# Second-half reuse of the split w13 weights through a DRAM copy, with the low-rank terms moved first in some product groups

A Trainium2 kernel in raw Bass, reviewed for correctness before it was run.

## The reference

~~~python
import numpy as np
import jax
import jax.numpy as jnp
def _softmax(x, axis=-1):
    return jax.nn.softmax(x, axis=axis)
def _gelu(x):
    return jax.nn.gelu(x, approximate=True)
def _silu(x):
    return jax.nn.silu(x)
def _sigmoid(x):
    return jax.nn.sigmoid(x)
def _layernorm(x, axis=-1, eps=1e-05):
    m = jnp.mean(x, axis=axis, keepdims=True)
    v = jnp.var(x, axis=axis, keepdims=True)
    return (x - m) / jnp.sqrt(v + eps)
def _scatter_add(tgt, idx, src, axis=0):
    return tgt.at[idx].add(src)
def _segment_sum(src, seg, n):
    return jax.ops.segment_sum(src, seg, n)
kernel_name = 'mk_seq_postln_d1_jaxref_r4_c45933'
def setup_inputs(seed: int=0):
    np.random.seed(seed)
    _w = jnp.asarray
    def _L0_attn_setup():
        import jax, jax.numpy as jnp
        import numpy as np
        K_FACTOR = 0.5
        key = jax.random.key(seed)
        k1, k2, k3, k4 = jax.random.split(key, 4)
        B, S, H, I = (1, 512, 1024, 2752)
        x = jax.random.normal(k1, (B, S, H), dtype=jnp.float32)
        w_gate = jax.random.normal(k2, (I, H), dtype=jnp.float32) * 0.02
        w_up = jax.random.normal(k3, (I, H), dtype=jnp.float32) * 0.02
        w_down = jax.random.normal(k4, (H, I), dtype=jnp.float32) * 0.02
        return {'x': x, 'w_gate': w_gate, 'w_up': w_up, 'w_down': w_down}
    _L0_attn_in = _L0_attn_setup()
    def _L0_ffn_setup():
        import jax, jax.numpy as jnp
        import numpy as np
        LORA_SCALING = 1.0 / 2.0
        def _qlora_linear(x, wq, A, B):
            w = jnp.tile(wq, (1, 4))
            base = x @ w.T
            lora = x @ A.T @ B.T
            return base + lora * LORA_SCALING
        key = jax.random.key(seed)
        ks = jax.random.split(key, 10)
        d, h, r = (1024, 2752, 2)
        return {'x': jax.random.normal(ks[0], (16, 1, d), dtype=jnp.float32), 'w1q': jax.random.normal(ks[1], (h, d // 4), dtype=jnp.float32) * 0.02, 'a1': jax.random.normal(ks[2], (r, d), dtype=jnp.float32) * 0.02, 'b1': jax.random.normal(ks[3], (h, r), dtype=jnp.float32) * 0.02, 'w3q': jax.random.normal(ks[4], (h, d // 4), dtype=jnp.float32) * 0.02, 'a3': jax.random.normal(ks[5], (r, d), dtype=jnp.float32) * 0.02, 'b3': jax.random.normal(ks[6], (h, r), dtype=jnp.float32) * 0.02, 'w2q': jax.random.normal(ks[7], (d, h // 4), dtype=jnp.float32) * 0.02, 'a2': jax.random.normal(ks[8], (r, h), dtype=jnp.float32) * 0.02, 'b2': jax.random.normal(ks[9], (d, r), dtype=jnp.float32) * 0.02}
    _L0_ffn_in = _L0_ffn_setup()
    _d = {'L0_attn_x': _L0_attn_in['x'], 'L0_attn_w_gate': _L0_attn_in['w_gate'], 'L0_attn_w_up': _L0_attn_in['w_up'], 'L0_attn_w_down': _L0_attn_in['w_down'], 'L0_ffn_w1q': _L0_ffn_in['w1q'], 'L0_ffn_a1': _L0_ffn_in['a1'], 'L0_ffn_b1': _L0_ffn_in['b1'], 'L0_ffn_w3q': _L0_ffn_in['w3q'], 'L0_ffn_a3': _L0_ffn_in['a3'], 'L0_ffn_b3': _L0_ffn_in['b3'], 'L0_ffn_w2q': _L0_ffn_in['w2q'], 'L0_ffn_a2': _L0_ffn_in['a2'], 'L0_ffn_b2': _L0_ffn_in['b2']}
    _x0 = _d['L0_attn_x']
    _d['L0_attn_x'] = jax.random.normal(jax.random.fold_in(jax.random.key(seed), 1), (2, 1024, 1024), dtype=_x0.dtype)
    del _x0
    return _d
def reference(L0_attn_x, L0_attn_w_gate, L0_attn_w_up, L0_attn_w_down, L0_ffn_w1q, L0_ffn_a1, L0_ffn_b1, L0_ffn_w3q, L0_ffn_a3, L0_ffn_b3, L0_ffn_w2q, L0_ffn_a2, L0_ffn_b2):
    def _L0_attn_ref(x, w_gate, w_up, w_down):
        import jax, jax.numpy as jnp
        import numpy as np
        K_FACTOR = 0.5
        s = jax.nn.silu(jnp.einsum('bsh,ih->bsi', x, w_gate))
        B, S, I = s.shape
        k = int(K_FACTOR * I)
        _, idx = jax.lax.top_k(-jnp.abs(s), k)
        flat = s.reshape(B * S, I)
        rows = jnp.arange(B * S)[:, None]
        flat = flat.at[rows, idx.reshape(B * S, k)].set(0.0)
        s = flat.reshape(B, S, I)
        s = s * jnp.einsum('bsh,ih->bsi', x, w_up)
        return jnp.einsum('bsi,hi->bsh', s, w_down)
    def _L0_ffn_ref(x, w1q, a1, b1, w3q, a3, b3, w2q, a2, b2):
        import jax, jax.numpy as jnp
        import numpy as np
        LORA_SCALING = 1.0 / 2.0
        def _qlora_linear(x, wq, A, B):
            w = jnp.tile(wq, (1, 4))
            base = x @ w.T
            lora = x @ A.T @ B.T
            return base + lora * LORA_SCALING
        gate = jax.nn.silu(_qlora_linear(x, w1q, a1, b1))
        up = _qlora_linear(x, w3q, a3, b3)
        return _qlora_linear(gate * up, w2q, a2, b2)
    x = L0_attn_x
    x = _layernorm(x + _L0_attn_ref(x, L0_attn_w_gate, L0_attn_w_up, L0_attn_w_down), axis=-1)
    x = _layernorm(x + _L0_ffn_ref(x, L0_ffn_w1q, L0_ffn_a1, L0_ffn_b1, L0_ffn_w3q, L0_ffn_a3, L0_ffn_b3, L0_ffn_w2q, L0_ffn_a2, L0_ffn_b2), axis=-1)
    return x
_drawn_inputs = setup_inputs
def setup_inputs(seed=0):
    import zlib
    import numpy as np
    out = dict(_drawn_inputs(seed))
    spreads = {}
    factors = {'L0_ffn_a1': 8.0,
     'L0_ffn_b1': 8.0,
     'L0_ffn_a3': 8.0,
     'L0_ffn_b3': 8.0,
     'L0_ffn_a2': 8.0,
     'L0_ffn_b2': 8.0}
    for name, (base, spread) in spreads.items():
        noise = np.random.default_rng([zlib.crc32(name.encode()), seed]).standard_normal(out[name].shape)
        drawn = base * np.exp(spread * noise) if base else spread * noise
        out[name] = jnp.asarray(drawn.astype(out[name].dtype))
    for name, factor in factors.items():
        out[name] = (out[name] * factor).astype(out[name].dtype)
    return out
~~~

## The kernel before

This version passed the check below.

Parts that the change does not touch are left out, as marked.

~~~python
from contextlib import ExitStack
import concourse.bass as bass
from concourse import mybir
F32 = mybir.dt.float32
F32R = mybir.dt.float32r
I8 = mybir.dt.int8
I32 = mybir.dt.int32
ALU = mybir.AluOpType
ACT = mybir.ActivationFunctionType
AX = mybir.AxisListType
P = 128
TOK, H, I = 2048, 1024, 2752
TB = 512
NB = TOK // TB
NT = TB // P
KH = H // P
CW = 512
WIDTHS = (CW, CW, CW, CW, 384, 320)
NJ = len(WIDTHS)
FIRST = [sum(WIDTHS[:j]) for j in range(NJ)]
assert sum(WIDTHS) == I
EW = 344
KEEP_FROM = I // 2
NC = -(-I // P)
TAIL = I - (NC - 1) * P
SQ = 32
GROUPS = P // SQ
RING = 5
SETS = [list(range(FIRST[j] // P, -(-(FIRST[j] + WIDTHS[j]) // P))) for j in range(NJ)]
ROUNDS = 6
BIG = 1.0e30
EPS = 1e-5
NG = NJ * KH
ND = 2 * NC
Y_ROWS = NT * H // TB
YC = NC - Y_ROWS
J_Y = next(j for j in range(NJ) if SETS[j][-1] >= YC)
J_ORDER = list(range(J_Y, NJ)) + list(range(J_Y - 1, -1, -1))
D_ORDER = [c for j in J_ORDER for c in SETS[j][::-1]]
Y_USED = 2 * (NC - SETS[J_Y][0])
assert TAIL == P // 2 and sorted(D_ORDER) == list(range(NC))
J_LAST = [J_Y - 1] + [j for j in J_ORDER if j != J_Y - 1]
D_LAST = [c for j in J_LAST for c in SETS[j][::-1]]
Y_USED_LAST = Y_USED + 2 * len(SETS[J_Y - 1])
XF_BANKS = ((4, 6, 5), (2, 3, 7), (5, 6, 7))
FOLDED = [(0, 0), (0, 1), (1, 0), (1, 1), (0, 2), (1, 2), (2, 0), (2, 1), (2, 2)]
Q4 = 4
HQ = H // Q4
KQ = HQ // P
IQ = I // Q4
CQ = -(-IQ // P)
LASTQ = IQ - (CQ - 1) * P
PAIR = 2 * LASTQ
R = 2
LORA = 0.5
STEPS = (CQ - 1) * Q4 + Q4 // 2
IB = (CQ - 1) * Q4 * P + Q4 // 2 * PAIR
T2 = PAIR
LR = T2 + R
assert T2 % 32 == 0 and LR <= P
NW2 = 2 * CQ
UP = 32
QUAD = (0, UP, 2 * UP, 3 * UP)
LX = QUAD[-1] + 3 * R
PAIRS = STEPS // 2
FOLDS = 2 * CQ
SENT_0 = (16, 20, 24, 32, 36, 43)
CAST_0 = (21, 25, 29, 37, 41, 47)
A_AT, A_LAST = (8, 11, 12, 13), (6, 8, 10, 12)
TOKENS_AT, TOKENS_LAST = (14, 15, 21, 24), (13, 14, 24, 28)
STORE_AT, STORE_LAST = (19, 22, 30, 31), (22, 25, 30, 35)
# ... lines 72 to 90 left out
LAST_D = down_at(NB - 1)
USED2 = LAST_D + ND
def rows_of(c):
    return P if c < CQ - 1 else PAIR
def rows2_of(c):
    return P if c < CQ - 1 else LR
def steps_of(c):
    return Q4 if c < CQ - 1 else Q4 // 2
def number(h, p, bb):
    return 2 * PAIRS * h + 2 * p + bb
def ends(p):
    return p % 2 == 1 or p == PAIRS - 1
def place(m):
    c = m // Q4
    return c, m - Q4 * c, rows_of(c)
class Steps:
    def __init__(self, eng, sem):
# ... lines 108 to 115 left out
        self.done()
        self.eng.sem_inc(passed, 1)
    def loop(self, i, per):
        self.outer.append((self.base, self.n))
        self.base, self.n = self.base + self.n + i * per, 0
    def end(self, per, count):
        assert self.n == per, (self.n, per)
        base, n = self.outer.pop()
        self.base, self.n = base, n + per * count
def program(nc, xT, xtok, wg, wu, wd, w13, w2, a13, arow, a2, b1, b3, out):
    x1 = nc.dram_tensor("x1", (NB, P, NT, H), F32, kind="Internal").ap()
    folded = nc.dram_tensor("folded", (3, P, NT * HQ), F32, kind="Internal").ap()
    turning = nc.dram_tensor("turning", (NB, NJ, P, NT * CW), F32, kind="Internal").ap()
    with ExitStack() as ctx:
        def sem(name):
            return ctx.enter_context(nc.semaphore(name))
        room = 212600
        arena = ctx.enter_context(nc.sbuf_tensor("arena", [P, room], I8))
        start = nc.sbuf_base - room if nc.sbuf_base >= room else 0
        at = {"next": start}
        def sb(name, shape, dt, size, offset=None):
            n = size
            for d in shape[1:]:
                n *= d
            o = at["next"] if offset is None else offset
            if offset is None:
                at["next"] = -(-(o + n) // 32) * 32
                assert at["next"] <= start + room, (name, at["next"] - start)
            at[name] = o
            return nc.alloc_sbuf_tensor_at(name, shape, dt, offset=o)
        v = sb("v", [P, NT, I], F32, 4)
        hTh = sb("hTh", [P, NC * TB], F32R, 4)
        hTl = sb("hTl", [P, NC * TB], F32R, 4)
        squares = sb("squares", [P, NC * TB], F32, 4, offset=at["hTh"])
        landed = sb("landed", [P, NC * TB], F32, 4, offset=at["hTl"])
        s0 = sb("s0", [P, NT * I], F32, 4, offset=at["hTh"])
        w0 = sb("w0", [P, NT * I], F32, 4, offset=at["hTl"])
        xTh = sb("xTh", [P, KH, TB], F32R, 4)
        xTl = sb("xTl", [P, KH, TB], F32R, 4)
        wh = sb("wh", [P, RING * CW], F32R, 4)
        wl = sb("wl", [P, RING * CW], F32R, 4)
        x_in_place = sb("x_in_place", [P, KH, TB], F32, 4, offset=at["xTl"])
        w_in_place = sb("w_in_place", [P, RING * CW], F32, 4, offset=at["wl"])
        sgn = sb("sgn", [P, NT, I], I8, 1)
        junkd = sb("junkd", [P, I], I8, 1)
        junka = sb("junka", [P, I // 2], I8, 1)
        ident = sb("ident", [P, P], F32, 4)
        y = sb("y", [P, NT, H], F32, 4, offset=at["hTh"] + YC * TB * 4)
        scr = sb("scr", [P, I // 2], F32, 4)
        mags = sb("mags", [P, NT, NJ], F32, 4)
# ... lines 166 to 190 left out
        assert at["junkd"] + 4 * H <= at["ident"]
        junkx = sb("junkx", [P, H], I8, 1, offset=at["scr"] + 4 * H)
        assert at["scr"] + 5 * H <= at["mags"]
        over = {"at": at["v"]}
        def put(name, shape, dt):
# ... lines 196 to 199 left out
            over["at"] = -(-(o + n) // 32) * 32
            return sb(name, shape, dt, 4, offset=o)
        w2h = put("w2h", [P, CQ, H], F32R)
        b13 = put("b13", [P, IB], F32R)
        a13s = put("a13s", [P, KH, LX], F32)
        a2raw = put("a2raw", [P, STEPS, R], F32)
# ... lines 206 to 210 left out
        w2l = put("w2l", [P, CQ, H], F32R)
        w2_in_place = sb("w2_in_place", [P, CQ, H], F32, 4, offset=at["w2l"])
        xa = put("xa", [P, 2, H], F32)
        assert over["at"] <= at["wh"]
        over["at"] = at["hTh"]
        xsh = put("xsh", [P, 2, KQ, TB], F32R)
        xsl = put("xsl", [P, 2, KQ, TB], F32R)
        lx = put("lx", [P, 2, TB], F32R)
        acc = put("acc", [P, 2, R, TB], F32)
        assert over["at"] <= at["y"]
        over["at"] = at["hTl"]
        hq0h = put("hq0h", [P, CQ, TB], F32R)
        hq0l = put("hq0l", [P, CQ, TB], F32R)
        hq1h = put("hq1h", [P, CQ, TB], F32R)
        w13l = put("w13l", [P, 2, 2, 512], F32R)
        assert over["at"] <= at["xTh"]
        over["at"] = at["wh"]
        hq1l = put("hq1l", [P, CQ, TB], F32R)
        w13h = put("w13h", [P, 2, 2, 512], F32R)
        assert over["at"] <= at["sgn"]
        hqh, hql = (hq0h, hq1h), (hq0l, hq1l)
        fold = (sb("fold0", [P, CQ, TB], F32, 4, offset=at["hq0l"]), sb("fold1", [P, CQ, TB], F32, 4, offset=at["hq1l"]))
        w13_in_place = sb("w13_in_place", [P, 2, 2, 512], F32, 4, offset=at["w13l"])
        ya = (sb("ya0", [P, 2, H], F32, 4, offset=at["w13l"]), sb("ya1", [P, 2, H], F32, 4, offset=at["w13h"]))
        over["at"] = at["sgn"]
        x1T = put("x1T", [P, 2, KH, P], F32)
        xf = put("xf", [P, KQ, P], F32)
        rep2 = put("rep2", [P, NT, P], F32)
        assert over["at"] <= at["ident"]
        over["at"] = at["sgn"]
        sg = put("sg", [P, 2, TB], F32)
        h2 = put("h2", [P, 2, TB], F32)
        over["at"] = at["sgn"]
        braw = put("braw", [P, IB], F32)
        assert over["at"] <= at["ident"]
        over["at"] = at["scr"]
        rest = put("rest", [P, TB], F32)
        sel = put("sel", [P, R, LR], F32)
        assert over["at"] <= at["mags"]
        halves = sb("halves", [P, KH // 2, P], F32, 4, offset=at["rest"])
        def down_done(name, h):
            c = (at[name] - at[h]) // (TB * 4)
# ... lines 253 to 256 left out
        psum = ctx.enter_context(nc.psum_tensor("banks", [P, 8, 512], F32))
        banks = [psum[:, i, :] for i in range(8)]
        raw_in = [sem(f"raw_in{i}") for i in range(RING)]
        w13_in = [[sem(f"w13_in{i}{w}") for w in range(2)] for i in range(2)]
        x_raw = [sem(f"x_raw{i}") for i in range(KH)]
        x_hi, x_lo = sem("x_hi"), sem("x_lo")
# ... lines 263 to 268 left out
        squares_done, t_hi, t_lo = sem("squares_done"), sem("t_hi"), sem("t_lo")
        t_out = sem("t_out")
        t_in = [sem(f"t_in{i}") for i in range(2)]
        d_done, d_evac = sem("d_done"), sem("d_evac")
        probe, signs = sem("probe"), sem("signs")
        flag_ready = sem("flag_ready")
        x_in, ve_ready, rstd_ready, nb_ready, norm_done, x1_out = (
            sem("x_in"), sem("ve_ready"), sem("rstd_ready"), sem("nb_ready"), sem("norm_done"), sem("x1_out"))
        xa_in = [sem(f"xa_in{i}") for i in range(2)]
        small_in, b_zero, b_in, b_ready, sel_ready = (
            sem("small_in"), sem("b_zero"), sem("b_in"), sem("b_ready"), sem("sel_ready"))
        l_fold = sem("l_fold")
        w13_hi, w13_lo, w13_used = sem("w13_hi"), sem("w13_lo"), sem("w13_used")
        x1t_done, x1t_ready, t1_done, l_ready = sem("x1t_done"), sem("x1t_ready"), sem("t1_done"), sem("l_ready")
        gg_done, uu_done, s_done, h_done, f_done = (
            sem("gg_done"), sem("uu_done"), sem("s_done"), sem("h_done"), sem("f_done"))
        xs_ready = sem("xs_ready")
        a_in, tok_done, xf_out, xf_in = sem("a_in"), sem("tok_done"), sem("xf_out"), sem("xf_in")
        xt_in = [sem(f"xt_in{i}") for i in range(2)]
        rep_ready, xf_turned, xs0_hi, xs0_ready = sem("rep_ready"), sem("xf_turned"), sem("xs0_hi"), sem("xs0_ready")
        acc_ready, t2_done, t2_ready = sem("acc_ready"), sem("t2_done"), sem("t2_ready")
        qh_done, ql_done, e_done, e_evac, out_done = (
            sem("qh_done"), sem("ql_done"), sem("e_done"), sem("e_evac"), sem("out_done"))
        y_in = [sem(f"y_in{i}") for i in range(2)]
        passed_dve, passed_pool, passed_pe, passed_sp = (
            sem("passed_dve"), sem("passed_pool"), sem("passed_pe"), sem("passed_sp"))
        exact_s = sem("exact_s")
        consts, dve_s, act_s, pool_s = sem("consts"), sem("dve_s"), sem("act_s"), sem("pool_s")
        block = ctx.enter_context(nc.Block())
        FRONT, BACK = slice(0, NT - 1), slice(NT - 1, NT)
        def ring(n, cols=CW):
            return slice(n % RING * CW, n % RING * CW + cols)
        J_A = next(j for j in range(NJ) if FIRST[j] + width(j) > I - H)
        def in_chunk(j, t):
            o = NT * FIRST[j] + t * width(j)
            return slice(o, o + width(j))
        def cols(j):
            return slice(FIRST[j], FIRST[j] + width(j))
        def h_part(h, j, g):
            n = len(SETS[j]) * P
# ... lines 309 to 315 left out
        def _(sp):
            def load(n, src, cols):
                if n >= RING:
                    sp.wait_ge(pe_used, n - RING + 1)
                sp.sem_inc(passed_sp, 1)
                sp.dma_start(w_in_place[:, ring(n, cols)], src).then_inc(raw_in[n % RING], 16)
            def load_gu(w, base, i):
# ... lines 323 to 417 left out
            def load_xa(b, t):
                sp.wait_ge(x1_out, 16 * NT * (b + 1))
                sp.sem_inc(passed_sp, 1)
                if t < 2:
                    sp.wait_ge(xf_turned, (6, 9)[t])
                else:
                    sp.wait_ge(x1t_done, t - 1)
                sp.sem_inc(passed_sp, 1)
                sp.dma_start(xa[:, (t + 1) % 2, :], x1[b, :, t, :]).then_inc(xa_in[t % 2], 16)
            def load_xf(b):
                sp.wait_ge(xf_out, 16 * NT * (b + 1))
                sp.sem_inc(passed_sp, 1)
                if b == 2:
                    sp.wait_ge(xf_turned, 2)
                    sp.sem_inc(passed_sp, 1)
                sp.dma_start(xa[:, b % 2, :], folded[b, :, :]).then_inc(xf_in, 16)
            def load_13(h, p):
                n = PAIRS * h + p
                if n >= 2:
                    sp.wait_ge(w13_used, n - 1)
                else:
                    sp.wait_ge(pe_used, LAST_D + Y_USED_LAST)
                if h and p < 2:
                    sp.sem_inc(passed_sp, 1)
                    sp.wait_ge(out_done, 16 * NT * (2 * h - 1))
                for w in range(2):
                    sp.sem_inc(passed_sp, 1)
                    sp.dma_start(w13_in_place[:, n % 2, w, :], w13[p, w, :, :]).then_inc(w13_in[n % 2][w], 16)
            def load_y(b):
                if b % 2 == 0:
                    sp.wait_ge(w13_used, PAIRS * (b // 2 + 1))
                    sp.sem_inc(passed_sp, 1)
                    for i in range(2):
                        sp.dma_start(ya[i][:, :, :], x1[b, :, 2 * i:2 * i + 2, :]).then_inc(y_in[0], 16)
                else:
                    if b == 1:
                        sp.wait_ge(x1_out, 16 * NT * NB)
                    else:
                        sp.wait_ge(out_done, 16 * NT * (b - 1))
                    sp.sem_inc(passed_sp, 1)
                    sp.dma_start(y[:, :, :], x1[b, :, :, :]).then_inc(y_in[1], 16)
            for d in range(ND):
                load_d(NB - 1, d)
# ... lines 461 to 464 left out
                if 5 <= d < 5 + 2 * NW2 and d % 2:
                    load_w2((d - 5) // 2)
                if 12 <= d < 18:
                    load_b((d - 12) // 2, d % 2)
                if d == 18:
                    load_small()
                if d in (33, 35):
                    load_xf((d - 33) // 2)
                if d == 34:
                    x_tiles(NB - 1)
            for p in range(2):
                load_13(0, p)
            for h in range(2):
                for p in range(2, PAIRS):
                    load_13(h, p)
                    if h == 0 and p == PAIRS - 2:
                        load_xf(2)
                    if h and p == PAIRS - 2:
                        load_y(3)
                load_y(2 * h)
                if h == 0:
                    load_xa(3, 0)
                    load_y(1)
                    for t in range(1, NT):
                        load_xa(3, t)
                    for p in range(2):
                        load_13(1, p)
            sp.wait_ge(out_done, 16 * NT * NB)
        @block.gpsimd
        def _(pool):
            nc.gpsimd.memset(ident[:], 0.0).then_inc(pool_s, 1)
            pool.wait_ge(pool_s, 1)
            nc.gpsimd.affine_select(out=ident[:], in_=ident[:], compare_op=ALU.not_equal, fill=1.0, base=0,
                                    pattern=[[-1, P]], channel_multiplier=1).then_inc(consts, 1)
            nc.gpsimd.iota(iota8[:], pattern=[[1, 8]], base=0, channel_multiplier=0,
                           allow_small_or_imprecise_dtypes=True).then_inc(consts, 1)
            nc.gpsimd.memset(mhalf[:], -0.5).then_inc(pool_s, 1)
            pool.wait_ge(pool_s, 2)
# ... lines 503 to 526 left out
            def low_gate(b):
                for i in range(NG):
# ... lines 529 to 531 left out
                    if b == 1 and KH <= i < KH + NT:
                        gate_times_up(NJ - 1, i - KH)
            def inv_std(n, whole=slice(0, NT)):
                pool.wait_ge(ve_ready, n + 1)
                nc.gpsimd.tensor_tensor(rstd[:, whole], ve[:, whole], mhalf[:, whole], ALU.pow).then_inc(rstd_ready, 1)
# ... lines 537 to 550 left out
            for d in range(ND):
                low_d(NB - 1, d)
                if d >= ND - NW2:
                    e = d - (ND - NW2)
                    c, sl, rows = e // 2, slice((e % 2) * 512, (e % 2 + 1) * 512), rows2_of(e // 2)
                    pool.wait_ge(w2_hi, e + 1)
                    less(w2h[0:rows, c, sl], w2l[0:rows, c, sl], w2_in_place[0:rows, c, sl], w2_lo)
            def low_13(h, p):
                n = PAIRS * h + p
                for w in range(2):
                    pool.wait_ge(w13_hi, 2 * n + w + 1)
                    less(w13h[:, n % 2, w, :], w13l[:, n % 2, w, :], w13_in_place[:, n % 2, w, :], w13_lo)
            def low_q(h, c, bb):
                rows = rows_of(c)
                pool.wait_ge(qh_done, FOLDS * h + 2 * c + bb + 1)
                nc.gpsimd.tensor_tensor(hql[bb][0:rows, c, :], fold[bb][0:rows, c, :], hqh[bb][0:rows, c, :].bitcast(F32),
                                        ALU.subtract).then_inc(ql_done, 1)
            def pairs(h):
                for p in range(PAIRS):
                    if p < PAIRS - 1:
                        low_13(h, p + 1)
                    if p and ends(p - 1):
                        low_q(h, (p - 1) // 2, 1)
                    if ends(p):
                        low_q(h, p // 2, 0)
                low_q(h, CQ - 1, 1)
            low_13(0, 0)
            pairs(0)
            inv_std(NB - 1)
            inv_std(NB)
            low_13(1, 0)
            inv_std(NB + 1)
            pairs(1)
            inv_std(NB + 2)
            inv_std(2 * NB - 1, FRONT)
            inv_std(2 * NB, BACK)
        @block.scalar
        def _(act):
            st = Steps(act, act_s)
            def high(landed, count, hi, piece):
                act.wait_ge(landed, count)
                nc.scalar.copy(hi, piece).then_inc(hi_done, 1)
            def high_ring(n, cols):
# ... lines 594 to 601 left out
            def evac(b, j):
                if b >= 2 and j == J_A:
                    act.wait_ge(tok_done, NT * (b - 1))
                for t in range(NT):
# ... lines 606 to 611 left out
                    dst = s0[:, in_chunk(j, t)] if b == 0 else v[:, t, cols(j)]
                    nc.scalar.activation(dst, banks[2 * t + j % 2][:, 0:width(j)], ACT.Silu).then_inc(g_freed, 1)
            def gate(b):
                for j in range(NJ):
# ... lines 616 to 668 left out
            def copy_u(j):
                for t in range(NT):
                    if t < NT - 1:
                        act.wait_ge(u_done, 3 * j + t + 1)
                    else:
                        act.wait_ge(pe_used, up_at(0) + KH * (j + 1))
                    nc.scalar.copy(w0[:, in_chunk(j, t)], banks[2 * t + j % 2][:, 0:width(j)]).then_inc(u0_copied, 1)
            def up_0(i):
                high_gu(up_at(0), i)
# ... lines 678 to 717 left out
            for d in range(ND):
                high_d(NB - 1, d)
                turned(NB - 1, NG + d)
                if d == 32:
                    act.wait_ge(tok_done, 3 * NT)
                    act.wait_ge(b_in, 16 * 12)
                    nc.scalar.mul(b13[0:LX, :], braw[0:LX, :], LORA).then_inc(b_ready, 1)
                if d >= ND - NW2 - 2 and d < ND - 2:
                    e = d - (ND - NW2 - 2)
                    c, sl, rows = e // 2, slice((e % 2) * 512, (e % 2 + 1) * 512), rows2_of(e // 2)
                    act.wait_ge(w2_raw[e], 16)
                    nc.scalar.copy(w2h[0:rows, c, sl], w2_in_place[0:rows, c, sl]).then_inc(w2_hi, 1)
            def high_13(h, p):
                n = PAIRS * h + p
                for w in range(2):
                    act.wait_ge(w13_in[n % 2][w], 16 * (n // 2 + 1))
                    if n == 0 and w == 0:
                        act.wait_ge(pe_used, USED2)
                    nc.scalar.copy(w13h[:, n % 2, w, :], w13_in_place[:, n % 2, w, :]).then_inc(w13_hi, 1)
            def high_xf(b, k):
                act.wait_ge(xf_turned, FOLDED.index((b, k)) + 1)
                nc.scalar.copy(xsh[:, b % 2, k, :], banks[XF_BANKS[b][k]]).then_inc(xs0_hi, 1)
            def turned_x(i):
                act.wait_ge(x1t_done, i + 1)
                if i >= 2:
                    act.wait_ge(t1_done, i - 1)
                    act.wait_ge(l_fold, i - 1)
                for n in range(2):
                    nc.scalar.copy(x1T[:, i % 2, 4 * n:4 * n + 4, :].rearrange("p k t -> p (k t)"), banks[5 + n])\
                        .then_inc(x1t_ready, 1)
            def high_q(h, c, bb):
                rows = rows_of(c)
                act.wait_ge(f_done, FOLDS * h + 2 * c + bb + 1)
                nc.scalar.copy(hqh[bb][0:rows, c, :], fold[bb][0:rows, c, :]).then_inc(qh_done, 1)
            def pairs(h):
                for p in range(PAIRS):
                    if p < PAIRS - 1:
                        high_13(h, p + 1)
                    rows = rows_of(p // 2)
                    for bb in range(2):
                        s = number(h, p, bb)
                        if p == bb == 0:
                            if h == 0:
                                act.wait_ge(b_ready, 2)
                            else:
                                act.wait_ge(l_fold, NT)
                        act.wait_ge(gg_done, 2 * (s + 1))
                        if s:
                            act.wait_ge(h_done, s)
                        nc.scalar.activation(sg[0:rows, :, :], psum[0:rows, 4 * (s % 2):4 * (s % 2) + 2, :], ACT.Silu)\
                            .then_inc(s_done, 1)
                        if bb == 1 and ends(p):
                            high_q(h, p // 2, 0)
# ... lines 771 to 777 left out
            def second(b):
                if b == 0:
                    for k in range(KQ):
                        high_xf(2, k)
                    act.wait_ge(nb_ready, NB)
                    for t in range(NT):
                        norm_x1(NB - 1, t)
                for t in range(NT):
                    if b == 1:
                        turned_x(t)
                    if b % 2 and t < 2:
                        if t == 0:
                            act.wait_ge(nb_ready, NB + b)
                        norm_out(b - 1, 2 * t)
                        norm_out(b - 1, 2 * t + 1)
                if b == 1:
                    high_13(1, 0)
            high_13(0, 0)
            for b in range(2):
                for k in range(KQ):
                    high_xf(b, k)
            pairs(0)
            second(0)
            second(1)
            pairs(1)
            second(2)
            second(3)
            for n, tiles in ((2 * NB - 1, range(NT - 1)), (2 * NB, (NT - 1,))):
                act.wait_ge(nb_ready, n + 1)
# ... lines 807 to 809 left out
        def _(dve):
            st = Steps(dve, dve_s)
            es = Steps(dve, exact_s)
            EXACT = 2 + 31 * (5 + NT) + NT + 1 + NT * (1 + 7 * (I // EW))
            V = nc.vector
# ... lines 815 to 865 left out
            def search(b):
# ... lines 867 to 895 left out
                Q = I // 2
# ... lines 897 to 983 left out
            def take_down(b1, n):
                dve.wait_ge(x_in, 16 * (b1 + 1))
                for t in range(NT):
# ... lines 987 to 990 left out
                    s = y[:, t, n * 512:(n + 1) * 512]
                    V.tensor_tensor(s, banks[2 * t + n][:, :], s, ALU.add).then_inc(d_evac, 1)
                dve.wait_ge(d_evac, 8 * b1 + 4 * (n + 1))
            def norm_sums(n, tile, tiles=range(NT), whole=slice(0, NT)):
                for t in tiles:
                    for i in range(2):
# ... lines 997 to 999 left out
                if tiles[-1] == whole.stop - 1:
# ... lines 1001 to 1004 left out
                    V.tensor_scalar(ve[:, whole], mv[:, whole, 1], EPS, None, ALU.add).then_inc(ve_ready, 1)
            def norm_bias(n, whole=slice(0, NT)):
                dve.wait_ge(rstd_ready, n + 1)
                V.scalar_tensor_tensor(out=nbias[:, whole], in0=mv[:, whole, 0], scalar=-1.0, in1=rstd[:, whole], op0=ALU.mult,
# ... lines 1009 to 1017 left out
            def take_up(b):
                masked(b, 0)
                for j in range(NJ):
                    for t in range(NT):
# ... lines 1022 to 1025 left out
                        else:
                            dve.wait_ge(pe_used, up_at(b) + KH * (j + 1))
                        V.tensor_tensor(s, banks[2 * t + j % 2][:, 0:width(j)], s, ALU.mult).then_inc(u_freed, 1)
                    turn(b, j)
                    if j < NJ - 1:
# ... lines 1031 to 1138 left out
            def fold_x(b, t):
                i = t
                dve.wait_ge(x1t_ready, 2 * (i + 1))
                if t == 0:
                    dve.wait_ge(uu_done, 4 * PAIRS)
                if i:
                    dve.wait_ge(xs_ready, i)
# ... lines 1146 to 1168 left out
            def pair(h, p, bb):
                s, c, rows = number(h, p, bb), p // 2, rows_of(p // 2)
                st.done()
                dve.wait_ge(uu_done, 2 * (s + 1))
                dve.wait_ge(s_done, s + 1)
                V.tensor_tensor(h2[0:rows, :, :], psum[0:rows, 4 * (s % 2) + 2:4 * (s % 2) + 4, :], sg[0:rows, :, :], ALU.mult)\
                    .then_inc(h_done, 1)
                dve.wait_ge(h_done, s + 1)
                total = fold[bb][0:rows, c, :]
                if p % 2 == 0:
# ... lines 1179 to 1201 left out
            def low_rank_h(b):
# ... lines 1203 to 1208 left out
                st.done()
                V.tensor_tensor(lo, banks[4][T2:LR, :], hi.bitcast(F32), ALU.subtract).then_inc(t2_ready, 1)
            def take_out(b, t):
                if t == 0:
                    dve.wait_ge(y_in[b % 2], (32, 16)[b % 2] * (b // 2 + 1))
                for n in range(2):
                    dve.wait_ge(e_done, 2 * NT * b + 2 * t + n + 1)
                    s = y_tile(b, t)[:, n * 512:(n + 1) * 512]
                    V.tensor_tensor(s, banks[2 * (t % 2) + n][:, :], s, ALU.add).then_inc(e_evac, 1)
            def pairs(h):
                for p in range(PAIRS):
# ... lines 1220 to 1258 left out
        def _(pe):
            pe.wait_ge(consts, 2)
            def three(dst, ah, al, bh, bl, start, stop):
                nc.tensor.matmul(dst, ah, bh, start=start, stop=False)
                nc.tensor.matmul(dst, ah, bl, start=False, stop=False)
                return nc.tensor.matmul(dst, al, bh, start=False, stop=stop)
            def chunk(b, base, j, done, first_waits, takes_x=False):
                for i in range(KH):
                    n = base + KH * j + i
# ... lines 1268 to 1349 left out
            def turn_folded(b, k):
# ... lines 1351 to 1353 left out
                else:
                    pe.wait_ge(h_done, 2 * PAIRS)
                pe.sem_inc(passed_pe, 1)
                if k < KQ:
                    pe.wait_ge(xf_in, 16 * (b + 1))
                else:
                    pe.wait_ge(rep_ready, 6 * (b + 1) if b == 2 else 12)
                for t in range(NT):
                    if k < KQ:
                        src = xa[:, b % 2, t * HQ + k * P:t * HQ + (k + 1) * P]
                    else:
                        src = rep[:, b, t, :] if b < 2 else rep2[:, t, :]
                    ins = nc.tensor.transpose(banks[bank][:, t * P:(t + 1) * P], src, ident[:, :])
                ins.then_inc(xf_turned, 1)
            def turn_x(i):
                pe.wait_ge(xa_in[i % 2], 16 * (i // 2 + 1))
                if i == 0:
                    pe.wait_ge(xs0_ready, 3 * KQ)
                else:
                    pe.wait_ge(x1t_ready, 2 * i)
                for k in range(KH):
                    ins = nc.tensor.transpose(banks[5 + k // 4][:, (k % 4) * P:(k % 4 + 1) * P],
                                              xa[:, (i + 1) % 2, k * P:(k + 1) * P], ident[:, :])
                ins.then_inc(x1t_done, 1)
            def low_rank(i):
                t = i
                pe.wait_ge(x1t_ready, 2 * (i + 1))
                pe.sem_inc(passed_pe, 1)
                if t == 0:
                    pe.wait_ge(l_ready, 3)
                    pe.sem_inc(passed_pe, 1)
                for k in range(KH):
                    ins = nc.tensor.matmul(banks[7][0:LX, t * P:(t + 1) * P], a13s[:, k, :], x1T[:, i % 2, k, :],
                                           start=k == 0, stop=k == KH - 1)
                ins.then_inc(t1_done, 1)
            def pair(h, p, bb):
                s, c, rows, n = number(h, p, bb), p // 2, rows_of(p // 2), PAIRS * h + p
                if p == 0 and h == 0:
                    pe.wait_ge(xs0_ready, KQ * (bb + 1))
                    if bb == 0:
                        pe.wait_ge(d_evac, 8 * NB)
                    else:
                        pe.wait_ge(l_ready, 2)
                    pe.sem_inc(passed_pe, 1)
                elif p == 0:
                    if bb == 0:
                        pe.wait_ge(xs0_ready, 3 * KQ)
                        pe.wait_ge(l_ready, 3)
                    else:
                        pe.wait_ge(xs_ready, NT)
                    pe.sem_inc(passed_pe, 1)
                    pe.wait_ge(x1t_ready, 2 * NT)
                    if bb:
                        pe.wait_ge(t2_ready, 2)
                    pe.sem_inc(passed_pe, 1)
                xh, xl = xsh[:, bb, :, :], xsl[:, bb, :, :]
                for w in range(2):
                    if bb == 0:
                        pe.wait_ge(w13_lo, 2 * n + w + 1)
                        pe.sem_inc(passed_pe, 1)
                    if p:
                        pe.wait_ge((s_done, h_done)[w], s - 1)
                        pe.sem_inc(passed_pe, 1)
                    for i in range(2):
                        if h and p == bb == 0:
                            pe.wait_ge(e_evac, 4 * NT - 3 + 2 * w + i)
                            pe.sem_inc(passed_pe, 1)
                        if h and p == 0 and bb == w == i == 1:
                            pe.wait_ge(l_ready, 4)
                            pe.sem_inc(passed_pe, 1)
                        if h == p == bb == i == 0 and w == 1:
                            pe.wait_ge(xs0_ready, 2 * KQ)
                            pe.sem_inc(passed_pe, 1)
                        dst = banks[4 * (s % 2) + 2 * w + i][0:rows, :]
                        for k in range(KQ):
                            mm = slice(k * 256 + i * P, k * 256 + i * P + rows)
                            ins = three(dst, w13h[:, n % 2, w, mm], w13l[:, n % 2, w, mm], xh[:, k, :], xl[:, k, :],
                                        k == 0, False)
                if bb == 1:
                    ins.then_inc(w13_used, 1)
                if h == p == bb == 0:
                    pe.wait_ge(l_ready, 1)
                    pe.sem_inc(passed_pe, 1)
                for i in range(2):
                    mm = slice((2 * p + i) * P, (2 * p + i) * P + rows) if p < PAIRS - 1 else \
                        slice(2 * p * P + i * rows, 2 * p * P + (i + 1) * rows)
                    for w, done in enumerate((gg_done, uu_done)):
                        p0 = QUAD[2 * i + w]
                        nc.tensor.matmul(banks[4 * (s % 2) + 2 * w + i][0:rows, :], b13[p0:p0 + 3 * R, mm],
                                         lx[p0:p0 + 3 * R, bb, :], start=False, stop=True).then_inc(done, 1)
            def low_rank_h(b):
                pe.wait_ge(acc_ready, b + 1)
                pe.sem_inc(passed_pe, 1)
                if b % 2 == 0:
                    pe.wait_ge(s_done, number(b // 2, PAIRS - 1, 1) + 1)
                else:
                    pe.wait_ge(t2_ready, b)
                pe.sem_inc(passed_pe, 1)
                for r in range(R):
                    ins = nc.tensor.matmul(banks[4][0:LR, :], sel[:, r, :], acc[:, b % 2, r, :], start=r == 0, stop=r == R - 1)
                ins.then_inc(t2_done, 1)
            def down_2(b):
                h, bb = b // 2, b % 2
                def bank_waits(t):
                    if bb == 0 and t < 2:
                        pe.wait_ge(h_done, number(h, PAIRS - 1, 0) + 1)
                    else:
                        pe.wait_ge(e_evac, 2 * (NT * b + t - 1))
                    pe.sem_inc(passed_pe, 1)
                def product(t, n, c):
                    rows, w, tt = rows2_of(c), slice(n * 512, (n + 1) * 512), slice(t * P, (t + 1) * P)
                    ins = three(banks[2 * (t % 2) + n][:, :], hqh[bb][0:rows, c, tt], hql[bb][0:rows, c, tt], w2h[0:rows, c, w],
                                w2l[0:rows, c, w], c == 0, c == CQ - 1)
                    if c == CQ - 1:
# ... lines 1468 to 1471 left out
                def turn_next(t):
                    if b == 0 and t == 0:
                        for k in range(KQ + 1):
                            turn_folded(2, k)
                    if b == 1:
# ... lines 1477 to 1481 left out
                pe.wait_ge(ql_done, FOLDS * h + 2 * (CQ - 1) + bb)
                pe.sem_inc(passed_pe, 1)
                all_but_last(0, 0)
                all_but_last(0, 1)
# ... lines 1486 to 1520 left out
def kernel(L0_attn_x, L0_attn_w_gate, L0_attn_w_up, L0_attn_w_down, L0_ffn_w1q, L0_ffn_a1, L0_ffn_b1, L0_ffn_w3q,
# ... lines 1522 to 1576 left out
    aps = [nc.dram_tensor(n, a.shape, F32, kind="ExternalInput").ap() for n, a in arrays.items()]
    o = nc.dram_tensor("out_y", (NB, P, NT, H), F32, kind="ExternalOutput").ap()
# ... lines 1579 to 1583 left out
~~~

## The change

The first half splits each w13 piece into its float32r high and low parts on the Scalar and Pool engines. This version stores both parts to a new DRAM tensor `split13` and has the second half load them straight into `w13h` and `w13l`, so neither engine repeats the split. The semaphore `w13_used` goes away and its waits move to `uu_done`. In the second half, odd-numbered steps after the first pair issue their low-rank matmuls before the main ones, so the gate banks finish before the up products are issued.

~~~diff
--- before.py
+++ after.py
@@ -124,8 +124,9 @@
         self.base, self.n = base, n + per * count
 def program(nc, xT, xtok, wg, wu, wd, w13, w2, a13, arow, a2, b1, b3, out):
     x1 = nc.dram_tensor("x1", (NB, P, NT, H), F32, kind="Internal").ap()
     folded = nc.dram_tensor("folded", (3, P, NT * HQ), F32, kind="Internal").ap()
+    split13 = nc.dram_tensor("split13", (PAIRS, 2, 2, P, 512), F32, kind="Internal").ap()
     turning = nc.dram_tensor("turning", (NB, NJ, P, NT * CW), F32, kind="Internal").ap()
     with ExitStack() as ctx:
         def sem(name):
             return ctx.enter_context(nc.semaphore(name))
@@ -230,8 +231,9 @@
         assert over["at"] <= at["sgn"]
         hqh, hql = (hq0h, hq1h), (hq0l, hq1l)
         fold = (sb("fold0", [P, CQ, TB], F32, 4, offset=at["hq0l"]), sb("fold1", [P, CQ, TB], F32, 4, offset=at["hq1l"]))
         w13_in_place = sb("w13_in_place", [P, 2, 2, 512], F32, 4, offset=at["w13l"])
+        w13_high = sb("w13_high", [P, 2, 2, 512], F32, 4, offset=at["w13h"])
         ya = (sb("ya0", [P, 2, H], F32, 4, offset=at["w13l"]), sb("ya1", [P, 2, H], F32, 4, offset=at["w13h"]))
         over["at"] = at["sgn"]
         x1T = put("x1T", [P, 2, KH, P], F32)
         xf = put("xf", [P, KQ, P], F32)
@@ -277,9 +279,10 @@
         xa_in = [sem(f"xa_in{i}") for i in range(2)]
         small_in, b_zero, b_in, b_ready, sel_ready = (
             sem("small_in"), sem("b_zero"), sem("b_in"), sem("b_ready"), sem("sel_ready"))
         l_fold = sem("l_fold")
-        w13_hi, w13_lo, w13_used = sem("w13_hi"), sem("w13_lo"), sem("w13_used")
+        w13_out = sem("w13_out")
+        w13_hi, w13_lo = sem("w13_hi"), sem("w13_lo")
         x1t_done, x1t_ready, t1_done, l_ready = sem("x1t_done"), sem("x1t_ready"), sem("t1_done"), sem("l_ready")
         gg_done, uu_done, s_done, h_done, f_done = (
             sem("gg_done"), sem("uu_done"), sem("s_done"), sem("h_done"), sem("f_done"))
         xs_ready = sem("xs_ready")
@@ -433,20 +436,33 @@
                 sp.dma_start(xa[:, b % 2, :], folded[b, :, :]).then_inc(xf_in, 16)
             def load_13(h, p):
                 n = PAIRS * h + p
                 if n >= 2:
-                    sp.wait_ge(w13_used, n - 1)
+                    sp.wait_ge(uu_done, 4 * (n - 1))
                 else:
                     sp.wait_ge(pe_used, LAST_D + Y_USED_LAST)
                 if h and p < 2:
                     sp.sem_inc(passed_sp, 1)
                     sp.wait_ge(out_done, 16 * NT * (2 * h - 1))
+                if h == 0 and p >= 2:
+                    sp.sem_inc(passed_sp, 1)
+                    sp.wait_ge(w13_out, 16 * 4 * (p - 1))
                 for w in range(2):
                     sp.sem_inc(passed_sp, 1)
-                    sp.dma_start(w13_in_place[:, n % 2, w, :], w13[p, w, :, :]).then_inc(w13_in[n % 2][w], 16)
+                    if h == 0:
+                        sp.dma_start(w13_in_place[:, n % 2, w, :], w13[p, w, :, :]).then_inc(w13_in[n % 2][w], 16)
+                    else:
+                        sp.dma_start(w13_high[:, n % 2, w, :], split13[p, w, 0]).then_inc(w13_in[n % 2][w], 16)
+                        sp.dma_start(w13_in_place[:, n % 2, w, :], split13[p, w, 1]).then_inc(w13_in[n % 2][w], 16)
+            def keep_13(p):
+                sp.wait_ge(w13_lo, 2 * (p + 1))
+                for w in range(2):
+                    sp.sem_inc(passed_sp, 1)
+                    sp.dma_start(split13[p, w, 0], w13_high[:, p % 2, w, :]).then_inc(w13_out, 16)
+                    sp.dma_start(split13[p, w, 1], w13_in_place[:, p % 2, w, :]).then_inc(w13_out, 16)
             def load_y(b):
                 if b % 2 == 0:
-                    sp.wait_ge(w13_used, PAIRS * (b // 2 + 1))
+                    sp.wait_ge(uu_done, 4 * PAIRS * (b // 2 + 1))
                     sp.sem_inc(passed_sp, 1)
                     for i in range(2):
                         sp.dma_start(ya[i][:, :, :], x1[b, :, 2 * i:2 * i + 2, :]).then_inc(y_in[0], 16)
                 else:
@@ -473,15 +489,21 @@
                 if d == 34:
                     x_tiles(NB - 1)
             for p in range(2):
                 load_13(0, p)
+            keep_13(0)
             for h in range(2):
                 for p in range(2, PAIRS):
                     load_13(h, p)
+                    if h == 0:
+                        keep_13(p - 1)
                     if h == 0 and p == PAIRS - 2:
                         load_xf(2)
                     if h and p == PAIRS - 2:
                         load_y(3)
+                if h == 0:
+                    keep_13(PAIRS - 1)
+                    sp.wait_ge(w13_out, 16 * 4 * PAIRS)
                 load_y(2 * h)
                 if h == 0:
                     load_xa(3, 0)
                     load_y(1)
@@ -566,9 +588,9 @@
                 nc.gpsimd.tensor_tensor(hql[bb][0:rows, c, :], fold[bb][0:rows, c, :], hqh[bb][0:rows, c, :].bitcast(F32),
                                         ALU.subtract).then_inc(ql_done, 1)
             def pairs(h):
                 for p in range(PAIRS):
-                    if p < PAIRS - 1:
+                    if h == 0 and p < PAIRS - 1:
                         low_13(h, p + 1)
                     if p and ends(p - 1):
                         low_q(h, (p - 1) // 2, 1)
                     if ends(p):
@@ -577,9 +599,8 @@
             low_13(0, 0)
             pairs(0)
             inv_std(NB - 1)
             inv_std(NB)
-            low_13(1, 0)
             inv_std(NB + 1)
             pairs(1)
             inv_std(NB + 2)
             inv_std(2 * NB - 1, FRONT)
@@ -750,9 +771,9 @@
                 act.wait_ge(f_done, FOLDS * h + 2 * c + bb + 1)
                 nc.scalar.copy(hqh[bb][0:rows, c, :], fold[bb][0:rows, c, :]).then_inc(qh_done, 1)
             def pairs(h):
                 for p in range(PAIRS):
-                    if p < PAIRS - 1:
+                    if h == 0 and p < PAIRS - 1:
                         high_13(h, p + 1)
                     rows = rows_of(p // 2)
                     for bb in range(2):
                         s = number(h, p, bb)
@@ -790,9 +811,9 @@
                             act.wait_ge(nb_ready, NB + b)
                         norm_out(b - 1, 2 * t)
                         norm_out(b - 1, 2 * t + 1)
                 if b == 1:
-                    high_13(1, 0)
+                    pass
             high_13(0, 0)
             for b in range(2):
                 for k in range(KQ):
                     high_xf(b, k)
@@ -1385,8 +1406,19 @@
                 for k in range(KH):
                     ins = nc.tensor.matmul(banks[7][0:LX, t * P:(t + 1) * P], a13s[:, k, :], x1T[:, i % 2, k, :],
                                            start=k == 0, stop=k == KH - 1)
                 ins.then_inc(t1_done, 1)
+            def low_rank_terms(h, p, bb, first):
+                s, rows = number(h, p, bb), rows_of(p // 2)
+                for i in range(2):
+                    mm = slice((2 * p + i) * P, (2 * p + i) * P + rows) if p < PAIRS - 1 else \
+                        slice(2 * p * P + i * rows, 2 * p * P + (i + 1) * rows)
+                    for w, done in enumerate((gg_done, uu_done)):
+                        p0 = QUAD[2 * i + w]
+                        ins = nc.tensor.matmul(banks[4 * (s % 2) + 2 * w + i][0:rows, :], b13[p0:p0 + 3 * R, mm],
+                                               lx[p0:p0 + 3 * R, bb, :], start=first, stop=not first)
+                        if not first:
+                            ins.then_inc(done, 1)
             def pair(h, p, bb):
                 s, c, rows, n = number(h, p, bb), p // 2, rows_of(p // 2), PAIRS * h + p
                 if p == 0 and h == 0:
                     pe.wait_ge(xs0_ready, KQ * (bb + 1))
@@ -1405,14 +1437,23 @@
                     pe.wait_ge(x1t_ready, 2 * NT)
                     if bb:
                         pe.wait_ge(t2_ready, 2)
                     pe.sem_inc(passed_pe, 1)
+                first = h == 1 and p > 0 and bb == 1
+                if first:
+                    pe.wait_ge(s_done, s - 1)
+                    pe.wait_ge(h_done, s - 1)
+                    pe.sem_inc(passed_pe, 1)
+                    low_rank_terms(h, p, bb, True)
                 xh, xl = xsh[:, bb, :, :], xsl[:, bb, :, :]
                 for w in range(2):
-                    if bb == 0:
+                    if bb == 0 and h == 0:
                         pe.wait_ge(w13_lo, 2 * n + w + 1)
                         pe.sem_inc(passed_pe, 1)
-                    if p:
+                    elif bb == 0:
+                        pe.wait_ge(w13_in[n % 2][w], 16 * ((PAIRS + 1 - n % 2) // 2) + 32 * ((p + 2) // 2 if p % 2 == 0 else (p + 1) // 2))
+                        pe.sem_inc(passed_pe, 1)
+                    if p and not first:
                         pe.wait_ge((s_done, h_done)[w], s - 1)
                         pe.sem_inc(passed_pe, 1)
                     for i in range(2):
                         if h and p == bb == 0:
@@ -1427,21 +1468,16 @@
                         dst = banks[4 * (s % 2) + 2 * w + i][0:rows, :]
                         for k in range(KQ):
                             mm = slice(k * 256 + i * P, k * 256 + i * P + rows)
                             ins = three(dst, w13h[:, n % 2, w, mm], w13l[:, n % 2, w, mm], xh[:, k, :], xl[:, k, :],
-                                        k == 0, False)
-                if bb == 1:
-                    ins.then_inc(w13_used, 1)
+                                        k == 0 and not first, first and k == KQ - 1)
+                        if first:
+                            ins.then_inc((gg_done, uu_done)[w], 1)
                 if h == p == bb == 0:
                     pe.wait_ge(l_ready, 1)
                     pe.sem_inc(passed_pe, 1)
-                for i in range(2):
-                    mm = slice((2 * p + i) * P, (2 * p + i) * P + rows) if p < PAIRS - 1 else \
-                        slice(2 * p * P + i * rows, 2 * p * P + (i + 1) * rows)
-                    for w, done in enumerate((gg_done, uu_done)):
-                        p0 = QUAD[2 * i + w]
-                        nc.tensor.matmul(banks[4 * (s % 2) + 2 * w + i][0:rows, :], b13[p0:p0 + 3 * R, mm],
-                                         lx[p0:p0 + 3 * R, bb, :], start=False, stop=True).then_inc(done, 1)
+                if not first:
+                    low_rank_terms(h, p, bb, False)
             def low_rank_h(b):
                 pe.wait_ge(acc_ready, b + 1)
                 pe.sem_inc(passed_pe, 1)
                 if b % 2 == 0:
~~~

## The check

The check is the build for the chip, then a run in the instruction-level simulator with its race detector on. The run must end, and the outputs must be finite and agree with the reference within bounds. The ways it can end:

A. it passes
B. a data race: two accesses to the same memory (SBUF, PSUM or DRAM) that nothing orders, a PSUM bank conflict among them
C. a semaphore race: a wait that different increments can meet, or an increment or clear that is not ordered with a wait and can change what the wait sees
D. deadlock or hang: instructions wait on each other for ever, whether the build finds the cycle, the simulator stops, or the run times out
E. NaN or inf turns up in an output or on the way
F. wrong values: finite, but they differ from the reference by more than the check allows
G. a read of memory that was never written or still holds another tile's data, or an access out of bounds
H. the build refuses the kernel: no space, an operand or instruction that the hardware rules do not allow, or a check of the builder such as low-precision accumulation
I. the chip stops the program with an error

## The review, before the run

Sizes: IQ=688, CQ=6, STEPS=22, PAIRS=11. Half 0 has n=0..10 and half 1 has n=11..21, in two slots.

**`w13_in` counts.** Half 0 adds 16 per load: slot 0 gets six (96) and slot 1 gets five (80). Half 1 adds 32 per load, because two DMAs share the semaphore.
- Even p is slot 1. The PE waits for 80+32·(p+2)/2, so 112 at p=0.
- Odd p is slot 0. The PE waits for 96+32·(p+1)/2, so 128 at p=1.

Each wait needs both DMAs. The next load of that slot follows `uu_done`, which follows the PE's own wait, so no later increment can stand in.

**`uu_done` for `w13_used`.** There are two increments per step, so 4 per n. `4 * (n - 1)` means pairs 0..n-2 are finished. In both orders the last up increment sits on the step's last matmul. `load_y` waits for 44 and 88, which are the totals.

**`w13_out`.** At `load_13(0, p)`, exactly keeps 0..p-2 have been issued, which is 64·(p-1), the value waited for. The final 704 is waited for before `load_y(0)` overwrites `w13l` and `w13h` through `ya`, and before any `split13` read. `keep_13` waits for `w13_lo`, and Pool had already waited for `w13_hi`, so both parts are complete. Slot reuse by Scalar and Pool follows through `w13_in`.

**Second-half writes into `w13_high`.** This is `ya1` space. `out_done` at 64 covers all four stores of block 0, as it did for `ya0`. SP has already passed that wait when it repeats it for p=1, so later stores do not matter.

**Deadlock.** `keep_13(p-1)` needs only loads already issued. `load_xf(2)` is still issued before the first half ends, and `load_y(0)` waits only on work inside `pairs(0)`. No cycle was found.

**PSUM, reordered groups.** `s_done` and `h_done` at s-1 free all four banks last used by step s-2. The low-rank matmul starts each bank, the main matmuls use start=False, and the last one stops. Rows match (128 or 96). Scalar reads the gate banks after two `gg_done` increments, while the PE writes other banks. `lx[:, 1]` was already waited for at p=0 (`l_ready` 4).

**Data.** All 512 columns of every piece are stored, so nothing unwritten is read. The bits are already rounded, and the F32 views avoid a casting DMA. A build rule that float32r operands come from a rounding producer could object to `w13_high`. However, it is a separate tensor, and `w13h` itself is written only by Scalar copies. Indexing `split13[p, w, 0]` with fewer indices resembles `ident[:]`.

**Least trusted: order lost with `low_13(1, 0)`.** That Pool call stood between `inv_std(NB)` and `inv_std(NB + 1)`. It waited for `w13_hi` from `high_13(1, 0)`, which Scalar issued after `norm_out(0, ...)`. So it also kept Pool from rewriting `rstd`, and the Vector engine from rewriting `nbias`, while Scalar still read them for block 0. Now only `ve_ready` orders this.

The old code already had `inv_std(NB + 2)` directly followed by `inv_std(2 * NB - 1, FRONT)`. There the block-2 `norm_out` reads face the same overwrite with no Pool work between, and that version passed. No dependence through the PE or the loads is visible for it. The guard must therefore be on the Vector side, before `ve_ready`. `norm_sums` takes an `n` that no shown line uses, which fits a `norm_done` wait in the omitted lines. The pair `inv_std(NB - 1)`, `inv_std(NB)` points the same way. This closes the suspicion by inference, not by a visible line.

Other order that ran through the splits is explicit: banks 5 and 6 by `x1t_ready`, bank 4 by `t2_ready`, bank 7 by `l_ready`, `sg` by `l_fold`, and `hql` by `ql_done`.

Chances: A 73%, B 11%, C 4%, D 3%, E 1%, F 2%, G 1%, H 4%, I 1%.

Forecast: A.

## The result

The version read memory that it had not written, or went out of bounds.

~~~text
RuntimeError: Attempt to read data for sbuf tensor w13_high_119 (id: 77) accessed memory that's potentially conflicting with
  - w13h_115 (line 146, 
~~~

## The repair

A later version passed the same check. Against the failing version:

~~~diff
--- before.py
+++ after.py
@@ -226,19 +226,18 @@
         w13l = put("w13l", [P, 2, 2, 512], F32R)
         assert over["at"] <= at["xTh"]
         over["at"] = at["wh"]
         hq1l = put("hq1l", [P, CQ, TB], F32R)
         w13h = put("w13h", [P, 2, 2, 512], F32R)
         assert over["at"] <= at["sgn"]
         hqh, hql = (hq0h, hq1h), (hq0l, hq1l)
         fold = (sb("fold0", [P, CQ, TB], F32, 4, offset=at["hq0l"]), sb("fold1", [P, CQ, TB], F32, 4, offset=at["hq1l"]))
         w13_in_place = sb("w13_in_place", [P, 2, 2, 512], F32, 4, offset=at["w13l"])
-        w13_high = sb("w13_high", [P, 2, 2, 512], F32, 4, offset=at["w13h"])
         ya = (sb("ya0", [P, 2, H], F32, 4, offset=at["w13l"]), sb("ya1", [P, 2, H], F32, 4, offset=at["w13h"]))
         over["at"] = at["sgn"]
         x1T = put("x1T", [P, 2, KH, P], F32)
         xf = put("xf", [P, KQ, P], F32)
         rep2 = put("rep2", [P, NT, P], F32)
         assert over["at"] <= at["ident"]
         over["at"] = at["sgn"]
         sg = put("sg", [P, 2, TB], F32)
         h2 = put("h2", [P, 2, TB], F32)
@@ -445,26 +444,26 @@
                     sp.wait_ge(out_done, 16 * NT * (2 * h - 1))
                 if h == 0 and p >= 2:
                     sp.sem_inc(passed_sp, 1)
                     sp.wait_ge(w13_out, 16 * 4 * (p - 1))
                 for w in range(2):
                     sp.sem_inc(passed_sp, 1)
                     if h == 0:
                         sp.dma_start(w13_in_place[:, n % 2, w, :], w13[p, w, :, :]).then_inc(w13_in[n % 2][w], 16)
                     else:
-                        sp.dma_start(w13_high[:, n % 2, w, :], split13[p, w, 0]).then_inc(w13_in[n % 2][w], 16)
-                        sp.dma_start(w13_in_place[:, n % 2, w, :], split13[p, w, 1]).then_inc(w13_in[n % 2][w], 16)
+                        sp.dma_start(w13h[:, n % 2, w, :].bitcast(F32), split13[p, w, 0]).then_inc(w13_in[n % 2][w], 16)
+                        sp.dma_start(w13l[:, n % 2, w, :].bitcast(F32), split13[p, w, 1]).then_inc(w13_in[n % 2][w], 16)
             def keep_13(p):
                 sp.wait_ge(w13_lo, 2 * (p + 1))
                 for w in range(2):
                     sp.sem_inc(passed_sp, 1)
-                    sp.dma_start(split13[p, w, 0], w13_high[:, p % 2, w, :]).then_inc(w13_out, 16)
-                    sp.dma_start(split13[p, w, 1], w13_in_place[:, p % 2, w, :]).then_inc(w13_out, 16)
+                    sp.dma_start(split13[p, w, 0], w13h[:, p % 2, w, :].bitcast(F32)).then_inc(w13_out, 16)
+                    sp.dma_start(split13[p, w, 1], w13l[:, p % 2, w, :].bitcast(F32)).then_inc(w13_out, 16)
             def load_y(b):
                 if b % 2 == 0:
                     sp.wait_ge(uu_done, 4 * PAIRS * (b // 2 + 1))
                     sp.sem_inc(passed_sp, 1)
                     for i in range(2):
                         sp.dma_start(ya[i][:, :, :], x1[b, :, 2 * i:2 * i + 2, :]).then_inc(y_in[0], 16)
                 else:
                     if b == 1:
                         sp.wait_ge(x1_out, 16 * NT * NB)
~~~

## Which parts matter

Each of these was run through the same check:

- only the part of the repair at lines 454 to 455 (from `sp.dma_start(w13_high[:, n % 2, w, :], split13[p, w, 0]).then_inc(w13_`) of the failing version: read memory that it had not written, or went out of bounds, as before
- only the part of the repair at lines 460 to 461 (from `sp.dma_start(split13[p, w, 0], w13_high[:, p % 2, w, :]).then_inc(w13_`) of the failing version: read memory that it had not written, or went out of bounds ("RuntimeError: Attempt to read data for sbuf tensor w13h_115 (id: 73) accessed memory that's potentially conflicting with /   - w13_high_119 (line 146, ")
- the repair without its part at lines 235 to 235 (from `w13_high = sb("w13_high", [P, 2, 2, 512], F32, 4, offset=at["w13h"])`) of the failing version: passed the check

## Why

**The lines.** The change adds another tensor over the bytes of `w13h`, which `ya[1]` already overlaid: `w13_high = sb("w13_high", [P, 2, 2, 512], F32, 4, offset=at["w13h"])`. The simulator follows which tensor's data a byte holds. For DMA and matmul reads like those here, it refuses a read through one tensor of bytes last written through another.

**Order of events.**
- In the first half the Scalar engine writes the high part through `w13h`: `nc.scalar.copy(w13h[:, n % 2, w, :], ...)`.
- Pool writes the low part through `w13l`.
- SP then runs `keep_13(0)`. `sp.wait_ge(w13_lo, 2 * (p + 1))` passes at 2, after both parts of both `w` are written.
- The next DMA, at p=0 and w=0, is `sp.dma_start(split13[p, w, 0], w13_high[:, p % 2, w, :])`. Nothing has been written through `w13_high` yet. Its only writer is the `else` branch of `load_13`, which runs for h=1.

So the bytes belong to `w13h` and the read is refused. The message names `w13_high_119` as the tensor read and `w13h_115` as the one in conflict. `keep_13` holds the only read of `w13_high` in the code, so the reader is certain. The data has been written, and the semaphore orders it; what fails is the name.

**The same fault in the other direction.** In the second half the load writes `w13_high`, and the PE reads `w13h` in `three(dst, w13h[...], w13l[...], ...)`. The run with only the store lines repaired shows this. It reports a read for `w13h_115` in conflict with `w13_high_119`. By then Pool no longer reads `w13h`, and all the keeps are finished, so the reader is a PE matmul of h=1.

**The repair.** Both pairs of DMA lines are needed.
- With only the load lines repaired (454 to 455), the check fails as before, because `keep_13` still reads `w13_high`.
- With only the store lines repaired (460 to 461), the first half gets through and the second half fails.
- Deleting the declaration does not matter: the repair without that part passed. Overlapping tensors are allowed, and the kernel has many. What matters is reading through a name that did not make the last write.

The repair stores from `w13h` and `w13l`, and loads back into them, through `.bitcast(F32)`. The view keeps the tensor and changes the dtype. It is probably needed on the destination. The Trainium skill's page "DMA: Bandwidth & Descriptors" says that a float32r destination always casts and that a casting DMA must be issued from GpSimd, while these DMAs are issued from SP. Loading into `w13h` without the bitcast was not run.

`w13_high` and `w13h` have the same offset, shape and element size, and so have `w13_in_place` and `w13l`. The repair therefore moves the same bytes in the same order. It satisfies the simulator's tracking and does not change the data or the synchronisation.

**What has nothing to do with it.** The replacement of `w13_used` by `uu_done`, the counts on `w13_out` and `w13_in`, the low-rank terms moved first, and the removed `high_13(1, 0)` and `low_13(1, 0)` all stay in the version that passes.

**Not settled.** The low part has the same pattern: `keep_13` reads `w13_in_place` after Pool wrote `w13l`, and the load writes `w13_in_place` before the PE reads `w13l`. By the same reasoning it should be refused too. The high DMA comes first, and every partial run changed the high and low lines together. Repairing only the high lines was not run.

## On a chip

Probably no harm: the two tensors of each pair have the same offset, shape and element size, and `w13_lo` and `w13_in` order the accesses, so the store and the matmul would take the right bytes. The Trainium skill's page "SBUF — State Buffer" describes an engine operand as one start address with step and count pairs, which leaves no place for a tensor's name. No chip run is shown.

## The review in hindsight

The step that stopped short is: "All 512 columns of every piece are stored, so nothing unwritten is read." As a statement about the data it holds, but it did not ask through which tensor each byte was last written. The section on second-half writes was right about the order, but it did not ask this either when it treated `w13_high` as "`ya1` space".

The review came close to the fault: "However, it is a separate tensor, and `w13h` itself is written only by Scalar copies." That sentence holds both facts. It used them only to dismiss a build rule on float32r and gave G 1%.

A table of writers and readers per name would have shown it. `w13_high` has no writer for h=0 but is read in `keep_13`. For h=1 it is written, and the bytes are read as `w13h`. Two older overlays keep to the opposite habit in the lines shown: before the change `w13_in_place` is written and then read under its own name, and `fold`, which the Vector engine's `pair` takes as `total`, is read as `fold`. `low_q` reads float32r bytes as F32 with `hqh[bb][0:rows, c, :].bitcast(F32)`, not through a second tensor.

The counts for `w13_in`, `w13_out` and `uu_done` were right. The place named as least trusted, the `rstd` order, is unchanged in the version that passes.

## What to carry to other kernels

When a change adds a tensor over the bytes of another, list for each name who writes it and who reads it. For this simulator, each DMA or matmul read of SBUF must go through the name that made the last write to those bytes, on the way out to DRAM and on the way back. Overlap alone is not refused: the repair passed with the extra declaration still there. To read the same bytes as another dtype of the same size, use a `bitcast` view of the one tensor, as the repair does.
